# A change to a kernel

A Trainium2 kernel in Tile. Each change is traced through the code before it is run; then its result is given, and at the end why.

## The inputs

The reference program's inputs, by name, type and shape:

~~~text
x: float32 [16, 256, 320]
ctx_2048: float32 [16, 256, 512]
fside_S_0: float32 [256]
L0_xattn_Wq: float32 [320, 320]
L0_xattn_Wk: float32 [512, 320]
L0_xattn_Wv: float32 [512, 320]
L0_xattn_Wk_ip: float32 [512, 320]
L0_xattn_Wv_ip: float32 [512, 320]
L0_xattn_Wout: float32 [320, 320]
L0_xattn_bout: float32 [320]
L1_xattn_W_q: float32 [320, 320]
L1_xattn_W_k: float32 [512, 320]
L1_xattn_W_v: float32 [512, 320]
L1_xattn_W_k_ip: float32 [512, 320]
L1_xattn_W_v_ip: float32 [512, 320]
L1_xattn_W_out: float32 [320, 320]
L1_xattn_b_out: float32 [320]
~~~

## The kernel

This version passes the check below. Parts that the changes do not touch are left out, as marked.

~~~python
from contextlib import ExitStack
import concourse.bass as bass
import concourse.tile as tile
from concourse import mybir
from concourse.masks import make_identity
from concourse._compat import with_exitstack
F32 = mybir.dt.float32
FR = mybir.dt.float32r
AF = mybir.ActivationFunctionType
ALU = mybir.AluOpType
AX = mybir.AxisListType
PSUM = bass.MemoryType.PSUM
DRAM = bass.MemoryType.DRAM
B = 16
S = 256
H = 20
HP = 24
D = 16
CP = 384
E = 512
T0 = 77
NIP = 4
BI = B * NIP
T1 = S - NIP
DUP = S // 2 - NIP
SCALE = 0.25
EPS2 = 1e-24
NG = H // 4
KS0 = 127
KS1 = 50
XROW = 48
CH = H * D
SIZES = dict(RAW=2, KST=2, NP=4, NR=4, CTA=2, CTB=2, WB=4, M=2)
NS = B * NG
LEAD = 4
def RAMP(t):
    return t if t < -5 or t > 3 else (t + 5) * 0.375
PINNED = {getattr(mybir.EngineType, e) for e in ("PE",)}
BANKS = {"T": 2, "P": 1, "X": 3}
# ... lines 40 to 67 left out
):
    nc = tc.nc
    f = lambda ap: ap.bitcast(F32)
    mm = nc.tensor.matmul
    def dma(out, in_):
        return nc.sync.dma_start(*(f(ap) if ap.dtype == FR else ap for ap in (out, in_)))
    const = ctx.enter_context(tc.tile_pool(name="const", bufs=1))
    dram = ctx.enter_context(tc.tile_pool(name="dram", bufs=1, space=DRAM))
    ps = ctx.enter_context(tc.tile_pool(name="ps", bufs=2, space=PSUM))
    sb = ctx.enter_context(tc.tile_pool(name="sb", bufs=2))
    turns = []
    def bank(tag="X"):
        turn = turns.pop(0) if turns and tag == "X" else "X"
        return own(turn) if turn != "X" else ps.tile([128, 512], F32, tag=tag, name=tag, bufs=BANKS[tag])
    whole = ps.tile([128, 1024], F32, tag="S0", name="S", bufs=1)
    kept = {t: [0] + [ps.tile([128, 512], F32, tag=f"{t}{i}", name=t, bufs=1) for i in range(BANKS[t])] for t in "TP"}
    def own(tag):
        n, *ring = kept[tag]
        kept[tag][0] += 1
        return ring[n % len(ring)]
    def scores(kept=False):
        s = whole if kept else ps.tile([128, 1024], F32, tag="S", name="S", bufs=1)
        return s.rearrange("p (h t) -> p h t", h=4)
    words, slots = {"ctb": 1024, "cta": 1024, "raw": 512, "rawc": 512, "both": 2 * (S - T0), "kb": 936, "si": 256, "sp": 128, "wC": 2 * 4 * (H * D + NIP), "mt": S, "mx": 2, "tmp": (NG + 1) * 48, "kst": 4 * S, "rs": 2 * S, "P": 4 * S}, {}
    def buf(tag, shape, dtype=F32, bufs=1, name=None):
        if tag in ("wB", "wD", "vr", "raw"):
            return sb.tile(shape, dtype, tag=tag, name=name or tag, bufs=bufs)
        size = 1
        for d in shape[1:]:
            size *= d
        if tag not in slots:
            slots[tag] = [0, dtype] + [const_tile([128, max(size, words.get(tag, 0))], f"{tag}_{i}", dtype) for i in range(bufs)]
        n, kind, *ring = slots[tag]
        assert kind == dtype and len(ring) == bufs, tag
        slots[tag][0] += 1
        t = ring[n % bufs][: shape[0], :size]
        names = "abcd"[: len(shape) - 1]
        if len(names) > 1:
            t = t.rearrange(f"p ({' '.join(names)}) -> p {' '.join(names)}", **dict(zip(names, shape[1:])))
        return t
    def const_tile(shape, tag, dtype=F32):
        return const.tile(shape, dtype, tag=tag, name=tag)
    kd = [dram.tile([B // 2, 3, CH, 2, S], F32, name="kd0"), dram.tile([B, 3, CH, 1, S], F32, name="kd1")]
    vipd = dram.tile([BI, CP], F32, name="vipd")
    x1d = dram.tile([B, CP, S], F32, name="x1d")
# ... lines 113 to 115 left out
    tmask = const_tile([128, 7], "tmask")
    anchors, written = {}, [True]
    def queued(inst, *behind):
        if written[0]:
            return inst
        for other in behind or [anchors.get(inst.ins.engine)]:
            if other is not None:
                tc.add_manual_dep(
                    inst.ins, other.ins.name, mybir.DependencyInfo(mybir.DependencyClass.NoSync, mybir.DependencyReason.DATA), reason="order"
                )
        return inst
    def anchor(inst):
        anchors[inst.ins.engine] = inst
        return inst
    def halves(hi, lo, src, eng=nc.vector, loaded=False):
        order = queued if loaded else lambda inst: inst
        if len(hi.shape) != len(src.shape):
            src = src.rearrange("p (d h) -> p d h", d=D)[:, :, :H]
        order(nc.scalar.copy(hi, src))
        for i, (to, *at) in enumerate(lo if isinstance(lo, list) else [(lo,)]):
            at = (slice(None), *at)
            order((nc.gpsimd if i and loaded else eng).tensor_sub(to, src[at], f(hi)[at]))
    def rounded(w, heads=True):
        hi, last, lo = w[:, :CH], w[:, CH : CH + 64], w[:, CH + 64 :]
        if not heads:
            return hi, [(lo[:, :256], slice(0, 256)), (last, slice(256, CH))]
        view = lambda t: t.rearrange("p (d h) -> p d h", h=H)
        return view(hi), [
            (view(lo), slice(0, 13)),
            (last[:, :4], 12, slice(16, H)),
            (view(last[:, 4:]), slice(13, D)),
        ]
    def columns(s, m):
        at = m * 128 if not s else CH + 64 + m * 128
        return slice(at, at + 128)
    def rows(w, k):
        return w[k * 128 : (k + 1) * 128]
    def in_turn(parts, wait, tag="raw", eng=nc.vector, later=False):
        ahead, parts, tags = [], list(parts), tag.split()
        for i in range(len(parts) + 1):
            if len(tags) > 1:
                new = () if i else range(len(parts))
            else:
                new = range(i + 1 if i else 0, min(i + 2, len(parts)))
            if i:
                halves(*ahead.pop(0), eng, wait)
            for j in new:
                src, hi, lo = parts[j]
                raw = buf(tags[j // 2 % len(tags)], [128, 512], bufs=2)
                shape = src.shape
                raw = raw[:, : shape[1]] if len(shape) == 2 else raw.rearrange("p (k n) -> p k n", k=shape[1])
                (queued if later else lambda inst: inst)(dma(raw, src))
                ahead.append((hi, lo, raw))
            if wait:
                yield
    def weights(w_d, tag, half=None, wait=0, raw="raw"):
        n = w_d.shape[1]
        kt = w_d.shape[0] // 128
        w = buf(tag, [128, kt, 2 * CH + 4], FR)
        heads = tag != "wF"
        yield from in_turn([(rows(w_d, k)[:, : n if heads else CH], *rounded(w[:, k], heads)) for k in range(kt)], wait, raw)
        if half is not None:
            nc.vector.tensor_scalar_mul(w[:, 2, CH : 2 * CH], f(w[:, 2, CH : 2 * CH]), half)
        return lambda s, k, m: w[:, k, columns(s, m)]
    def weights_by_column(w_d, wait=0, raw="raw"):
        parts = [buf("wB", [128, 2, 4, 128], FR, bufs=SIZES["WB"]) for m in range(3)]
        src = w_d.rearrange("(k p) n -> p k n", p=128)
        yield from in_turn([(src[:, :, m * 128 : (m + 1) * 128], w[:, 0], w[:, 1]) for m, w in enumerate(parts)], wait, raw)
        return lambda s, k, m: parts[m.start // 128][:, s, k]
    def weights_by_row(w_d, wait=0, raw="raw"):
        parts = [buf("wB", [128, 2 * CH + 4], FR, bufs=SIZES["WB"]) for k in range(4)]
        yield from in_turn([(rows(w_d, k), *rounded(w)) for k, w in enumerate(parts)], wait, raw)
        return lambda s, k, m: parts[k][:, columns(s, m)]
    def prod(out, lhs, rhs, kt):
        terms = [(k, a, b) for k in range(kt) for a, b in ((0, 0), (0, 1), (1, 0))]
        first = last = None
        for i, (k, a, b) in enumerate(terms):
            last = mm(out, lhs(a, k), rhs(b, k), start=i == 0, stop=i == len(terms) - 1)
            first = first or last
        return first, last
    def prod_m(out, w, m, rhs, kt):
        if m < 2:
            prod(out, lambda s, k: w(s, k, m), rhs, kt)
            return out
        for i in range(2 * kt):
            mm(out, w(0, i // 2, 2), rhs(i % 2, i // 2), start=i == 0, stop=i == 2 * kt - 1)
        return out
    def evacuate(hi, lo, out, m):
        if m < 2:
            return halves(hi, lo, out)
        hi, lo = hi[:64], lo[:64]
        both = buf("both", list(hi.shape), bufs=2)
        nc.scalar.copy(hi, out[:64])
        nc.scalar.copy(both, out[64:])
        nc.vector.tensor_sub(out[:64], out[:64], f(hi))
        nc.vector.tensor_add(lo, out[:64], both)
    def context(b, n, wait=0):
        tiles, parts = [], []
        for k in range(0, 4, 3 - n):
            src = cT_d[:, b * S : (b + n) * S].rearrange("(k p) t -> p k t", p=128)[:, k : k + 3 - n]
            ct = buf("cta" if n == 1 or k < 2 else "ctb", [128, 2, 512], FR, bufs=SIZES["CTA" if n == 1 or k < 2 else "CTB"], name="ct")
            split = lambda t: t.rearrange("p (k t) -> p k t", t=n * S)
            parts.append((src, split(ct[:, 0]), split(ct[:, 1])))
            tiles.append(ct)
        yield from in_turn(parts, wait, "rawc raw" if b == 2 and n == 2 else "rawc", nc.gpsimd if wait and b != 2 else nc.vector, n == 2 and b > 2)
        if n == 2:
            return lambda s, k: tiles[k][:, s].rearrange("p (b t) -> p b t", b=2)
        return lambda s, k: tiles[k // 2][:, s, (k % 2) * S : (k % 2 + 1) * S]
    def split(src, neg, eng, tag):
        hl = buf(tag, [128, 5, S], FR)
        order = queued if tag == "hq" else lambda inst: inst
        order(nc.scalar.copy(hl[:, 0:3], src))
        order(eng.tensor_sub(hl[:, 3:5], src[:, 0:2], f(hl[:, 0:2])))
        order(nc.vector.scalar_tensor_tensor(hl[:, 2], f(hl[:, 2]), neg, src[:, 2], op0=ALU.mult, op1=ALU.add))
        return hl
    ct = [buf(t, [128, 2, 512], FR, bufs=2, name="ct") for t in ("cta", "cta", "ctb", "ctb")]
    ct0 = {0: lambda s, k, tiles=ct: tiles[k][:, s].rearrange("p (b t) -> p b t", b=2)}
    wkt = buf("wA", [128, 4, 2 * CH + 4], FR)
    wk0 = lambda s, k, m: wkt[:, k, columns(s, m)]
    wqt = buf("wE", [128, 3, 2 * CH + 4], FR)
    wkit = [buf("wB", [128, 2 * CH + 4], FR, bufs=SIZES["WB"]) for k in range(4)]
    wki0 = lambda s, k, m: wkit[k][:, columns(s, m)]
    x0 = buf("xq", [128, 3, S])
    wvt, wvit = buf("wC", [128, 2, 4, 320], FR), [buf("wD", [128, 2, 2, 320], FR, bufs=2) for j in range(2)]
    wv0, wvi0 = [lambda s, k: wvt[:, s, k]], [lambda s, k: wvit[k // 2][:, s, k % 2]]
    wq, wo = [lambda s, k, m: wqt[:, k, columns(s, m)]], []
# ... lines 242 to 250 left out
    qs = [const_tile([128, 4, S], f"qs{i}", FR) for i in range(SIZES["NR"])]
    ks = [const_tile([128, 4, S], f"ks{i}", FR) for i in range(SIZES["NR"])]
    V0W, V1W = 17, 22
    vr = [buf("vr", [128, 3, H * V0W + 16], bufs=3) for i in range(3)]
    vcols = lambda v, w: v[:, :, : H * w].rearrange("p t (h e) -> p t h e", e=w)
    mk = const_tile([128, 8], "mk")
    bo = const_tile([128, 2, 3], "bo")
    zone = const_tile([128, 32], "zone")
    hsn = const_tile([128, 3, 8, 2, 16], "hsn")
    def constants():
        nc.vector.memset(zone, 0.0)
        nc.vector.memset(zone[:, 21:22], 1.0)
        for i in range(SIZES["NR"]):
            nc.gpsimd.memset(f(ks[i]), 0.0)
        nc.gpsimd.memset(f(buf("q", [128, 2, 3, S], FR))[64:, :, 2], 0.0)
        for v in vr:
            nc.gpsimd.memset(v[:, :, H * V0W :], 0.0)
            nc.gpsimd.memset(vcols(v, V0W)[:, 2, :, 16], 1.0)
    def marks():
        for v in vr:
            for t in range(2):
                nc.gpsimd.tensor_copy(vcols(v, V0W)[:, t, :, 16], tmask[:, t : t + 1].to_broadcast([128, H]))
    def fields():
        ind0 = buf("nt", [128, 2, 8, 32], bufs=2, name="ind0").rearrange("p a f c -> p (a f c)")[:2, :S]
        dma(ind0, ind0_d)
        yield
        ind0r = buf("mt", [8, S], FR, name="ind0r")[:2]
        nc.scalar.copy(ind0r, ind0)
        yield
        for i in range(SIZES["NR"]):
            dma(ks[i][XROW + T0 : KS0], ind0r.unsqueeze(1).to_broadcast([2, 4, S]))
        yield
    rn = const_tile([128, BI], "rn")
    kip = const_tile([128, 2, 3, BI], "kip", FR)
    def keys_out(d, m, kst, b=slice(None)):
        rows = slice(m * 128, min(m * 128 + 128, CH))
        n = rows.stop - rows.start
        for r, s in ((slice(0, 2), 0), (slice(2, 3), 1)):
            src = kst[:n, s, b].rearrange("p b t -> p (b t)").unsqueeze(1)
            dma(d[r, rows, b].rearrange("r p b t -> p r (b t)"), src.to_broadcast([n, r.stop - r.start, src.shape[2]]))
    kts = {}
    def keys0(c):
        if c not in ct0:
# ... lines 294 to 296 left out
            get("m0t", 2 * c - 1)
            ct0[c] = yield from tiles
        ct = ct0[c]
        kt = kts[c] = buf("kb", [128, 3, 2, 2, T0 + 1], FR, name="kt")
        for m in range(3):
            kst = buf("kst", [128, 2, 2, S], FR, bufs=SIZES["KST"])
            for w, lo, hi, a, z in ((wk0, 0, T0 + 1, 0, T0), (wki0, T0 - 1, S, T0, S)):
                kp = bank()[:, : 2 * (hi - lo)].rearrange("p (b t) -> p b t", b=2)
                prod_m(kp, w, m, lambda s, k: ct(s, k)[:, :, lo:hi], 4)
                n = 64 if m == 2 else 128
                evacuate(kst[:, 0, :, a:z], kst[:, 1, :, a:z], kp[:, :, a - lo : z - lo], m)
                if a:
                    keys_out(kd[0][c], m, kst)
                else:
                    nc.gpsimd.tensor_copy(kt[:n, m, :, :, :T0], f(kst[:n, :, :, :T0]))
                yield
    def keys_first():
        ct = ct0[0]
        kst = [buf("kst", [128, 2, 2, S], FR, bufs=SIZES["KST"]) for i in range(2)]
        kst.append(buf("ho", [128, 5 * S], FR)[:, : 4 * S].rearrange("p (s b t) -> p s b t", s=2, b=2))
        kt = kts[0] = buf("kb", [128, 3, 2, 2, T0 + 1], FR, name="kt")
        nc.gpsimd.memset(f(kt), 0.0)
        out = lambda lo, hi: bank()[:, : 2 * (hi - lo)].rearrange("p (b t) -> p b t", b=2)
        kp = [out(0, T0 + 1) for m in range(3)]
        for k in range(4):
            for m in range(3):
                terms = ((0, 0), (0, 1), (1, 0))[: 3 if m < 2 else 2]
                for i, (a, c) in enumerate(terms):
                    mm(kp[m], wk0(a, k, m), ct(c, k)[:, :, : T0 + 1], start=k + i == 0, stop=k == 3 and i == len(terms) - 1)
            yield
        for m in range(3):
            n = 64 if m == 2 else 128
            evacuate(kst[m][:, 0, :, :T0], kst[m][:, 1, :, :T0], kp[m][:, :, :T0], m)
            nc.gpsimd.tensor_copy(kt[:n, m, :, :, :T0], f(kst[m][:n, :, :, :T0]))
        yield
        for m in range(3):
            kp = out(T0 - 1, S)
            prod_m(kp, wki0, m, lambda s, k: ct(s, k)[:, :, T0 - 1 : S], 4)
            evacuate(kst[m][:, 0, :, T0:], kst[m][:, 1, :, T0:], kp[:, :, 1:], m)
            keys_out(kd[0][0], m, kst[m], slice(0, 1))
            yield
        for m in range(3):
            keys_out(kd[0][0], m, kst[m], slice(1, 2))
        yield
    def values0_(b):
        ct, i = ct0[b // 2], b % 2
        V = vr[(b + 2) % 3]
        for t, (w,), lo, sc in ((0, wv0, 0, tmask[:, 0:1]), (1, wvi0, 0, tmask[:, 1:2]), (2, wvi0, 128, 1.0)):
            vp = bank()[:, :320]
            prod(vp, lambda s, k: ct(s, k)[:, i, lo : lo + 128], lambda s, k: w(s, k), 4)
            nc.scalar.activation(
                vcols(V, V0W)[:, t, :, 0:16], vp.rearrange("p (h d) -> p h d", d=D), AF.Copy, scale=sc
            )
            yield
        return V
    def tokens0(b):
        ct, i = ct0[b // 2], b % 2
        M = buf("M", [T0, 2, S], FR, bufs=SIZES["M"])
        nc.gpsimd.memset(f(M[:, :, :T0]), 0.0)
        gp = bank()
        lo = 64
        prod(gp[:T0, : S - lo], lambda s, k: ct(s, k)[:, i, :T0], lambda s, k: ct(s, k)[:, i, lo:S], 4)
        src = gp[:T0, T0 - lo : S - lo]
        nc.scalar.activation(M[:, 0, T0:], src, AF.Copy, scale=0.5)
        nc.vector.scalar_tensor_tensor(M[:, 1, T0:], src, 0.5, f(M[:, 0, T0:]), op0=ALU.mult, op1=ALU.subtract)
        yield
        return M
    w1, v1t, gmt = {}, [], []
    def weights1():
        cipn = buf("rawc", [128, 512], bufs=2, name="cipn")[:BI]
        dma(cipn, cip_d)
        hop = w1["hop"] = dram.tile([128, CP], F32, name="hop")
# ... lines 369 to 373 left out
        nc.vector.tensor_reduce(nrm, sq, axis=AX.X, op=ALU.add)
# ... lines 375 to 383 left out
        rp = bank()
# ... lines 385 to 387 left out
        raw = buf("rawc", [128, 4, BI], bufs=2, name="cipT")
# ... lines 389 to 392 left out
    def weights7():
        cip = w1["cip"]
        wki1 = yield from weights_by_row(wki1_d, 0.3, "rawc")
        for m in range(3):
            kp = prod_m(bank()[:, :BI], wki1, m, lambda s, k: cip[:, s, k], 4)
            evacuate(kip[:, 0, m], kip[:, 1, m], kp, m)
            yield
        w1["k"] = yield from weights(wk1_d, "wA", None, 0.3, "rawc")
# ... lines 401 to 403 left out
        parts = [(wv1_d[k * 128 : (k + 1) * 128], wv[:, 0, k, : H * D], wv[:, 1, k, : H * D]) for k in range(4)]
# ... lines 405 to 426 left out
    def weights2():
        wq.append((yield from weights(wq1_d, "wE", tmask[:, 3:4], 0.3, "rawc")))
    def weights4(l):
        wo.append((yield from weights((wo0_d, wo1_d)[l], "wF", tmask[:, 4:5], (0.1, 0.3)[l], "rawc")))
    def weights3():
        gm = buf("vr", [128, 3 * (H * V0W + 16)], FR, bufs=3, name="gm")
        gm = gm[:, : 7 * 128].rearrange("p (g n) -> p g n", n=128)
        nc.gpsimd.memset(f(gm), 0.0)
        gmt.append(gm)
        yield
        if len(gmt) == 2:
            one, two = [buf("rs", [128, 2 * S], bufs=2, name="one") for i in range(2)]
            w1["vb"], w1["mhalf"] = one[:, :CP], one[:, CP : CP + NG * 8]
            w1["pT"], w1["pip"] = two[:, :S], two[:, S:].rearrange("p (f c) -> p f c", c=32)
            nc.vector.memset(w1["mhalf"], -0.5)
            nc.gpsimd.memset(w1["pip"], 0.0)
    ct1, doubled = {}, {}
    def keys1(b):
        ct = ct1[b] = yield from context(b, 1, 0.3)
# ... lines 446 to 464 left out
        ct = ct1[b]
        V, G, wv = v1t[b % 2], gmt[b % 2], w1["wv"]
# ... lines 467 to 470 left out
        for t, lo, sc in ((0, 0, 1.0), (1, DUP, tm)):
# ... lines 472 to 482 left out
        for t, lo in ((0, 0), (1, DUP)):
# ... lines 484 to 509 left out
    def project(l, w, a, evac):
        terms = [(s, k, t) for k in range(2) for s, t in ((0, k), (0, 3 + k), (1, k))] + [(0, 2, 2), (1, 2, 2)]
        for m in range(3):
            pp = bank()[:, :S]
            if m < 2:
                for i, (s, k, t) in enumerate(terms):
                    mm(pp, w(s, k, m), a[:, t], start=i == 0, stop=i == len(terms) - 1)
            else:
                for t in (0, 3, 1, 4, 2):
                    mm(pp, w(0, t % 3, 2), a[:, t], start=t == 0, stop=t == 2)
            evac(m, pp)
            yield
    def queries(l, a):
        qh = buf("q", [128, 2, 3, S], FR)
        def evac(m, pp):
            evacuate(qh[:, 0, m], qh[:, 1, m], pp, m)
        qd = dram.tile([3, CH, S], F32, tag=f"qd{l}", name=f"qd{l}", bufs=2)
# ... lines 527 to 538 left out
    def stack_rows(d, g):
        return d[:, :CH].rearrange("r (d h) t -> (r d) h t", h=H)[:, 4 * g : 4 * g + 4]
    def load(src, tag, late=False):
        x = buf(tag, [128, 3, S])
        order = queued if late else lambda inst: inst
        order(dma(x, src.rearrange("(k p) t -> p k t", p=128)))
        return x
    def queries0(b):
        x = b and load(xT_d[b], "xq", b > 1 and b % 2)
        yield
        xs = split(x, tmask[:, 5:6], nc.gpsimd, "hq") if b else xs0.pop()
        yield
        return (yield from queries(0, xs))
    def semantic0(b):
        qh, qd = get("q0", b)
        NT = T0 + 1
        kt = kts[b // 2][:, :, :, b % 2]
        yield
        mh = get("m0t", b)
        tps = []
        for t in range(2):
            sf = bank()
            for k in range(3):
                qt = lambda h: qh[:, h, k, t * 128 : (t + 1) * 128]
                for h in range(2):
                    mm(sf[:, : 2 * NT].rearrange("p (s n) -> p s n", s=2), qt(h), kt[:, k], start=k + h == 0, stop=k + h == 3)
            sp = buf("sp", [128, T0], bufs=2)
            nc.scalar.copy(sp, sf[:, NT : NT + T0])
            nc.vector.tensor_add(sp, sp, sf[:, :T0])
            mz = buf("mx", [128, 2], bufs=2)
            mx, zs = mz[:, 0:1], mz[:, 1:2]
            nc.vector.tensor_reduce(mx, sp, axis=AX.X, op=ALU.max)
            nc.vector.tensor_scalar_mul(mx, mx, -SCALE)
            tps.append((sp, mx, sp, zs))
            yield
        for sp, mx, tp, zs in tps:
            nc.scalar.activation(tp, sp, AF.Exp, bias=mx, scale=SCALE, accum_out=zs)
        yield
        for sp, mx, tp, zs in tps:
            nc.vector.reciprocal(zs, zs)
            nc.scalar.activation(tp, tp, AF.Copy, scale=zs)
        yield
        tpp = bank()
        for t in range(2):
            nc.tensor.transpose(tpp[:T0, t * 128 : (t + 1) * 128], tps[t][2], ident)
        tph = buf("tph", [T0, 2, S], FR, bufs=2)
        nc.scalar.copy(tph[:, 0], tpp[:T0, :S])
        nc.vector.tensor_sub(tph[:, 1], tpp[:T0, :S], f(tph[:, 0]))
        yield
        rs = buf("rs", [128, 2, S], bufs=2)
        rp = bank().rearrange("p (t q) -> p t q", t=2)
        for t in range(2):
            mm(rp[:, t], mh[:, 0, t * 128 : (t + 1) * 128], tph[:, 1], start=True, stop=False)
            mm(rp[:, t], mh[:, 1, t * 128 : (t + 1) * 128], tph[:, 0], start=False, stop=True)
        nc.scalar.activation(rs, rp, AF.Exp, scale=SCALE)
        yield
        return qd, tph, rs, mh
    QK, P, W, R = {}, {}, {}, {}
    def stacks0(k, parts="KQTM"):
        b, g = divmod(k, NG)
        Q, K = QK[k] = qs[k % SIZES["NR"]], ks[k % SIZES["NR"]]
        for part in parts:
            if part == "K":
                anchor(dma(K[0:XROW], stack_rows(kd[0][b // 2][:, :, b % 2], g)))
            elif part == "Q":
                dma(Q[0:XROW], stack_rows(get("q0", b)[1], g))
            elif g < SIZES["NR"]:
                tph, mh = get("s0", b)[1::2] if part == "T" else (None, get("m0t", b))
                if part == "T":
                    dma(Q[XROW : XROW + T0], tph[:, 0:1].to_broadcast([T0, 4, S]))
                else:
                    dma(K[XROW : XROW + T0, :, T0:], mh[:, 0:1, T0:].to_broadcast([T0, 4, S - T0]))
    def stacks1(k):
        b, g = divmod(k - NS, NG)
        n = 2 * SIZES["NR"]
        i = ((NS - SIZES["NR"]) % SIZES["NR"]) * 2 + (k - NS) % n
        Q, K = QK[k] = [x[i // 2 % SIZES["NR"]][:, 2 * (i % 2) : 2 * (i % 2) + 2] for x in (qs, ks)]
        get("k1", b)
        qd = get("o1", b)
        for u in range(2):
            rows = slice(64 * u, 64 * u + XROW)
            hs = slice(2 * u, 2 * u + 2)
            if k - NS < n:
                dma(K[64 * u + XROW : 64 * u + KS1], w1["ind"])
            dma(K[rows], stack_rows(kd[1][b][:, :, 0], g)[:, hs])
            dma(Q[rows], stack_rows(qd, g)[:, hs])
    maxes, issues = {}, {}
    def score0(k, t):
        Q, K = QK[k]
        if t == 0:
            maxes[k] = buf("mn", [128, 2, 4, 2], FR, bufs=2)
        mn = maxes[k]
        sp = scores(True)
        for h in range(4):
            mm(sp[:, h], Q[: XROW + T0, h, t * 128 : (t + 1) * 128], K[: XROW + T0, h], start=True, stop=True)
        nc.vector.tensor_reduce(mn[:, t, :, 0], sp[:, :, :T0], axis=AX.X, op=ALU.max)
        anchor(nc.vector.tensor_reduce(mn[:, t, :, 1], sp[:, :, T0:], axis=AX.X, op=ALU.max))
    def maxima0(k, queue=nc.scalar):
        Q, mn = QK[k][0], maxes[k]
        mp = bank()
        for t in range(2):
            mm(mp[:8, t * 128 : (t + 1) * 128], mn[:, t].rearrange("p h a -> p (h a)"), ident_r, start=True, stop=True)
        mt = buf("mt", [8, S], FR)
        nc.scalar.copy(mt, mp[:8, :S])
        for h in range(4):
            issues[k] = queue.dma_start(f(Q[XROW + T0 : KS0, h]), f(mt[2 * h : 2 * h + 2]))
    def turned0(k, t):
        rs = get("s0", k // NG)[2]
        Q, K = QK[k]
# ... lines 648 to 660 left out
    def attend0(k):
        b, g = divmod(k, NG)
        v, pv = get("v0", b), own("P")
        for vt in range(3):
            values0(k, pv, v, vt)
        settle0(b, g, pv)
# ... lines 667 to 678 left out
        yield 1.0
    def values0(k, pv, v, vt):
        t, o = ((0, 0), (0, S), (1, S))[vt]
        for s in range(4):
            h = V0W * (4 * (k % NG) + s)
            mm(
                pv[32 * s : 32 * s + 32, o : o + S],
                v[:, vt, h : h + 32],
                P[k, s // 2][:, t, s % 2],
                start=vt < 2,
                stop=vt != 1,
            )
# ... lines 691 to 697 left out
        tmp = buf("tmp", [128, 2, 8, 16], bufs=2)
# ... lines 699 to 703 left out
    def gather(l, b):
        n = l * B + b - 1
        while n >= 0 and ("taken", n) not in results:
            step((f"c{n // B}", n % B))
        hT = buf("hT", [128, 3, S])
        for p in range(3):
            nc.vector.transpose(hT[:, p], hsn[:, p].rearrange("p f r d -> p (f r d)"))
        results["gathered", l, b] = hT
        return hT
    def finish(l, b, hT, resid, extra=None):
        if extra is not None:
            yield from extra(hT)
# ... lines 716 to 721 left out
        def evac(m, pp):
            n = 128 if m < 2 else 64
            nc.vector.scalar_tensor_tensor(
                y[:n, m], pp[:n], bo[:n, l, m : m + 1], resid[:n, m], op0=ALU.add, op1=ALU.add
            )
            if m == 2:
                nc.vector.tensor_add(y[:64, 2], y[:64, 2], pp[64:])
                if l == 0:
                    nc.scalar.copy(y[64:, 2], y[:64, 2])
        yield from project(l, wo[l], hh, evac)
        return y
    image = {}
    def image_scores(k, t, sp):
        b, g = divmod(k - NS, NG)
        if (g, t) == (0, 0):
            image[b] = buf("sq", [128, 2, 4, NG * NIP], bufs=2)
        sq = image[b]
        nc.vector.tensor_copy(sq[:, t, :, NIP * g : NIP * (g + 1)], sp[:, :, T1:S])
        if (g, t) == (NG - 1, 1):
            sd = dram.tile([128, 2, 4, NG * NIP], F32, tag="sd", name="sd", bufs=2)
            dma(sd, sq)
            later(0.6, lambda: image_out(b, sd))
    def image_out(b, sd):
        si = image[b] = buf("si", [128, 8, NG * NIP], bufs=3)
        for s in range(4):
            for u in range(2):
                dma(si[32 * s : 32 * s + 32, 4 * u : 4 * u + 4], sd[:, u, s].rearrange("(a r) x -> r a x", r=32))
# ... lines 749 to 755 left out
        def turned():
            for j in range(2):
                for u in range(2):
                    rows = slice(64 * u, 64 * u + KS1)
                    mm(st[u][:, j], c[1][rows, j, lo : lo + 128], c[0][rows, j], start=True, stop=True)
        def plain():
            for j in range(2):
                for u in range(2):
                    rows = slice(64 * u, 64 * u + XROW)
                    mm(sp[:, 2 * u + j], a[0][rows, j, t * 128 : (t + 1) * 128], a[1][rows, j], start=True, stop=True)
            image_scores(k + 2, t, sp)
            anchor(nc.vector.tensor_reduce(maxes[k + 2][:, t], sp[:, :, :T1], axis=AX.X, op=ALU.max))
# ... lines 768 to 778 left out
    def maxima1(k):
        Q, mn = QK[k][0], maxes[k]
        mp = bank()
        for t in range(2):
            mm(mp[:4, t * 128 : (t + 1) * 128], mn[:, t], ident_r, start=True, stop=True)
        mt = buf("mt", [8, S], FR)[:4].unsqueeze(1)
        nc.scalar.copy(mt[:, 0], mp[:4, :S])
        for u in range(2):
            nc.scalar.dma_start(
                f(Q[64 * u + XROW : 64 * u + KS1]), f(mt[2 * u : 2 * u + 2].to_broadcast([2, 2, S]))
            )
    def rounded1(k, u):
        R[k, u] = buf("ctb", [128, 2, 2, S], FR, bufs=SIZES["CTB"], name="ph")
        W[k, u] = buf("wB", [128, 2, 2, S], bufs=SIZES["WB"], name="wt")
        for t in range(2):
            nc.scalar.activation(R[k, u][:, t], P[k, u][:, t], AF.Copy, scale=0.5)
            anchor(nc.gpsimd.tensor_sub(W[k, u][:, t], P[k, u][:, t], f(R[k, u][:, t])))
    blocks = (((0, 0), (2, 1), (4, 0), (5, 1)), ((1, 0), (3, 1), (6, 1)))
    def norm1(k, u, n):
        gm = get("t1", k // NG - B)[1]
        yp = bank().rearrange("p (h t) -> p h t", h=2)
        for i, (gb, kt) in enumerate(blocks[n]):
            mm(yp, gm[:, gb], R[k, u][:, kt], start=i == 0, stop=i == len(blocks[n]) - 1)
        nc.vector.tensor_mul(W[k, u][:, n], yp, W[k, u][:, n])
    def attend1(k):
        pv = bank("P")
        ours, before = k < 2 * NS, k > NS
# ... lines 806 to 847 left out
    def settle1(k, pv):
# ... lines 849 to 866 left out
        if g == NG - 1:
            nc.gpsimd.tensor_copy(hn[:, 2, :, 1], hn[:, 2, :, 0])
            later(0.4, lambda: gather(1, b))
    def image_softmax(b, lo=0, hi=NG):
        gs, n = slice(lo, hi), hi - lo
        nt, si = norms[b][:, gs], image[b]
# ... lines 873 to 889 left out
        nc.vector.tensor_reduce(m4, a, axis=AX.X, op=ALU.max)
# ... lines 891 to 893 left out
        nc.scalar.activation(a, a, AF.Exp, scale=SCALE)
        yield
        z4 = small(1, "z4")
        nc.vector.tensor_reduce(z4, a, axis=AX.X, op=ALU.add)
# ... lines 898 to 911 left out
    def close1(b):
        hT, (pT, bd) = results["gathered", 1, b], get("i1", b)
        def extra(hT):
            for p in range(3):
                ip = bank()[:, :S]
                mm(ip, bd[:, p * 128 : (p + 1) * 128], pT, start=True, stop=True)
                nc.vector.tensor_add(hT[:, p], hT[:, p], ip)
                yield
        y = yield from finish(1, b, hT, load(x1d[b], "xc"), extra)
        dma(out_d[b].rearrange("(k p) t -> p k t", p=128), y)
    def close0(b):
        x1 = yield from finish(0, b, results["gathered", 0, b], resid0.pop() if b == 0 else load(xT_d[b], "xc"))
        dma(x1d[b].rearrange("(k p) t -> p k t", p=128), x1)
    def open1(b):
        x = load(x1d[b], "xq")
        yield
        xs = split(x, tmask[:, 5:6], nc.gpsimd, "hq")
        yield
        get("w2")
        qh, qd = yield from queries(1, xs)
        return qd
    results, tasks, clock, delayed = {}, {}, [-99.0], []
    def task(key, times, make, *needs):
        tasks[key] = [times, 0, make, needs, len(tasks)]
    def step(key):
        t = tasks[key]
        if callable(t[2]):
            for n in t[3]:
                get(*n)
            t[2] = t[2]()
        try:
            next(t[2])
            t[1] += 1
        except StopIteration as e:
            results[key] = e.value
            del tasks[key]
    def get(*key):
        while key not in results:
            step(key)
        return results[key]
    def when(key):
        times, i, _, _, n = tasks[key]
        return times[min(i, len(times) - 1)], n
    def later(slots, make):
        delayed.append((clock[0] + slots, make))
    def fill(now):
        clock[0] = now
        for x in sorted(delayed, key=lambda x: x[0]):
            if x[0] <= now:
                delayed.remove(x)
                x[1]()
        while tasks:
            key = min(tasks, key=when)
            if when(key)[0] > now:
                break
            step(key)
    def shifted(n, *times):
        return [RAMP(n + t) for t in times]
    resid0 = []
    FIRST = {"k0": [-1, 0.2, 0.6, 0.6, 1, 1.2, 1.6, 1.6, 2, 2.2, 2.6], "s0": [-1, -1, -1, -1, -1, 0.2, 0.6]}
    for c in range(B // 2):
        n, k = 10 * c, [("k0", c)] if c else []
        task(("k0", c), FIRST["k0"] if c == 1 else shifted(n, -14.4, -13.3, -13, -12.4, -12, -11.4, -10.8, -9.8, -9.4, -9, -8.4), (lambda c=c: keys0(c)) if c else keys_first,
             *([("w4", 0)] if c > 1 else []))
        task(("q0", 2 * c), shifted(n, -11.8, -11, -10, -9, -8), lambda b=2 * c: queries0(b))
        task(("q0", 2 * c + 1), shifted(n, -5.4, -4, -3, -2.8, -2), lambda b=2 * c + 1: queries0(b))
        task(("m0t", 2 * c), shifted(n, -7.4), lambda b=2 * c: tokens0(b), *k)
        task(("m0t", 2 * c + 1), shifted(n, -4.8), lambda b=2 * c + 1: tokens0(b), *k)
        task(("v0", 2 * c), shifted(n, -7, -5.4, -5), lambda b=2 * c: values0_(b), *k)
        task(("v0", 2 * c + 1), shifted(n, -4, -3.8, -3.4), lambda b=2 * c + 1: values0_(b), *k)
        for b, t in ((2 * c, (-7.4, -6.4, -6, -5.4, -5, -4.4, -3.4)), (2 * c + 1, (-2.4, -1.8, -1.4, -1, -0.8, 0, 1.2))):
            task(("s0", b), FIRST["s0"] if b == 1 else shifted(n, *t), lambda b=b: semantic0(b), ("q0", b), ("m0t", b))
            task(("c0", b), shifted(5 * b, *((6, 7.6, 8, 8.2) if b % 2 == 0 else (6, 7.2, 8.2, 9.2) if b < B - 1 else (7, 7.67, 8, 8.67))), lambda b=b: close0(b), ("gathered", 0, b), ("w4", 0))
    for b in range(B):
        n = NS + 5 * b
        task(("k1", b), shifted(n, -7, -6.67, -6.33, -5.67, -5, -4.67), lambda b=b: keys1(b), ("w2",), *([("grams", b - 1)] if b else []), *([("w4", 1)] if b > 2 else []))
        task(("t1", b), shifted(n, -3.67, -3, -2.67, -2.33, -1.67), lambda b=b: tokens1(b), ("k1", b), ("w3", b % 2))
        task(("o1", b), shifted(n, -8.33, -7.67, -6.67, -5.33, -4.33, -4), lambda b=b: open1(b), ("w7",), ("c0", b), *([("o1", b - 1)] if b else []))
# ... lines 990 to 1002 left out
    def stacks(k):
        if 0 <= k < 2 * NS:
            (stacks0 if k < NS else stacks1)(k)
    def ahead(k, t):
        if k < NS:
            score0(k, t)
        else:
            both1(k - 2, t)
    def maxima(k):
        if k < 2 * NS:
            (maxima0 if k < NS else maxima1)(k)
    xs0 = []
    def begin():
        parts = lambda *keys: [step(key) for key in keys if key in tasks]
        k0, q0, s0, m0, v0 = [(t, 0) for t in ("k0", "q0", "s0", "m0t", "v0")]
        k1, q1, s1, m1, v1 = [(t, 1) for t in ("k0", "q0", "s0", "m0t", "v0")]
        landed = {}
        places = [buf("rs", [128, 2, S], bufs=2).rearrange("p t q -> p (t q)") for i in range(2)]
        xc = buf("xc", [128, 3, S]).rearrange("p k t -> p (k t)")
        places += [xc[:, :320], xc[:, 320:]]
        def land(*names):
            for n in names:
                src, hi, lo, tag = first[n]
                raw = places.pop(0) if tag is None else buf(tag, [128, 512], bufs=SIZES["NP"] if tag == "P" else 2)
                raw = landed[n] = raw[:, : src.shape[1]]
                dma(raw, src)
        def high(*names):
            for n in names:
                nc.scalar.copy(first[n][1], view(n))
        def low(*names, eng=nc.vector):
            for n in names:
                lo = first[n][2]
                for to, *at in lo if isinstance(lo, list) else [(lo,)]:
                    at = (slice(None), *at)
                    eng.tensor_sub(to, view(n)[at], f(first[n][1])[at])
        def view(n):
            src, hi = landed[n], first[n][1]
            return src if len(hi.shape) == len(src.shape) else src.rearrange("p (d h) -> p d h", d=D)[:, :, :H]
# ... lines 1041 to 1149 left out
_ORDER = [
# ... lines 1151 to 1155 left out
def _layout(np, inputs):
    a = {k: np.asarray(v) for k, v in inputs.items()}
    x, c = a["x"], a["ctx_2048"]
    def cols_dh(w):
        w = w.reshape(w.shape[0], H, D).transpose(0, 2, 1)
        return np.pad(w, ((0, 0), (0, 0), (0, HP - H))).reshape(w.shape[0], CP)
    def twice(w, axis):
        return np.concatenate([w, np.take(w, range(256, 320), axis)], axis)
    def by_slot(w):
        w = w.reshape(NG, 4, D, -1)
        w = np.concatenate([w, w[-1:]])
        return w.reshape(3, 2, 4, D, -1).transpose(0, 2, 1, 3, 4).reshape(CP, -1)
    def bias(v):
        return twice(v, 0).reshape(3, 128).T
    p = np.arange(128)
    t = np.arange(S)
    o = {
# ... lines 1173 to 1176 left out
        "mk": np.tile(a["fside_S_0"].reshape(8, 32).T, (4, 1)),
# ... lines 1178 to 1200 left out
def kernel(**inputs):
# ... lines 1202 to 1206 left out
    for name, a in zip(_ORDER, _layout(_np, inputs)):
        arrays[f"in_{name}_dram"] = a
        args.append(nc.dram_tensor(f"in_{name}_dram", a.shape, F32, kind="ExternalInput").ap())
    args.append(nc.dram_tensor("out_0_dram", (B, CP, S), F32, kind="ExternalOutput").ap())
# ... lines 1211 to 1216 left out
~~~

## The check

Each version is built for the chip and then run in the instruction-level simulator with its race detector on. The run must end, and the outputs must be finite and agree with the reference within bounds. A version can fail by a data race, a semaphore race, a deadlock, NaN or inf, wrong values, a read of memory that it has not written, or a refusal by the build. The simulator fills memory that was never written with NaN and refuses most reads of bytes that still belong to an earlier tile. Tile gives a tile its slot at its first write; tiles of one tag take their slots in the order in which the code first writes them, while other ready work may be reordered; a deadlock over slots is found when the kernel is built. The race detector takes semaphore waits and drains, with what follows from them, as order. Queue order serves between TensorE's matmuls and transposes, except in the row-tile case below; on another engine it does not order a compute instruction's write after an earlier compute instruction's read, whatever the distance. It also counts as data races, when nothing orders them, two engines on one PSUM bank and 32-partition quadrant, reads included; two matmuls from different row tiles of one tiling mode into one bank and quadrant; and two Pool instructions in which different Q7 cores both read or both write the same 16 partitions, the cores being counted from each operand's start partition. A wait on an engine's compute instruction covers its earlier compute instructions. Most reads of SBUF or PSUM bytes last written under another tensor's name are refused, padding included.

## Change 1, to the kernel above

~~~diff
--- before.py
+++ after.py
@@ -22,6 +22,10 @@
 NIP = 4
 BI = B * NIP
 T1 = S - NIP
+LI = S - T0
+IB, TA = 205, 384
+TB, TE = TA + T0, TA + 2 * T0
+CW = TB + 128
 DUP = S // 2 - NIP
 SCALE = 0.25
 EPS2 = 1e-24
@@ -88,7 +92,7 @@
     def scores(kept=False):
         s = whole if kept else ps.tile([128, 1024], F32, tag="S", name="S", bufs=1)
         return s.rearrange("p (h t) -> p h t", h=4)
-    words, slots = {"ctb": 1024, "cta": 1024, "raw": 512, "rawc": 512, "both": 2 * (S - T0), "kb": 936, "si": 256, "sp": 128, "wC": 2 * 4 * (H * D + NIP), "mt": S, "mx": 2, "tmp": (NG + 1) * 48, "kst": 4 * S, "rs": 2 * S, "P": 4 * S}, {}
+    words, slots = {"ctb": 2 * CW, "cta": 2 * CW, "raw": TE, "rawc": TE, "both": 2 * (S - T0), "kb": 936, "si": 256, "sp": 128, "wC": 2 * 4 * (H * D + NIP), "mt": S, "mx": 2, "tmp": (NG + 1) * 48, "kst": 4 * S, "rs": 2 * S, "P": 4 * S}, {}
     def buf(tag, shape, dtype=F32, bufs=1, name=None):
         if tag in ("wB", "wD", "vr", "raw"):
             return sb.tile(shape, dtype, tag=tag, name=name or tag, bufs=bufs)
@@ -161,10 +165,17 @@
                 halves(*ahead.pop(0), eng, wait)
             for j in new:
                 src, hi, lo = parts[j]
-                raw = buf(tags[j // 2 % len(tags)], [128, 512], bufs=2)
-                shape = src.shape
-                raw = raw[:, : shape[1]] if len(shape) == 2 else raw.rearrange("p (k n) -> p k n", k=shape[1])
-                (queued if later else lambda inst: inst)(dma(raw, src))
+                raw = buf(tags[j // 2 % len(tags)], [128, TE], bufs=2)
+                pieces = src if isinstance(src, list) else [(lambda raw: raw, src)]
+                if isinstance(src, list):
+                    raw = raw[:, :TE]
+                    if tags[j // 2 % len(tags)] == "raw":
+                        nc.vector.memset(raw[:, LI:IB], 0.0)
+                else:
+                    shape = src.shape
+                    raw = raw[:, : shape[1]] if len(shape) == 2 else raw[:, : shape[1] * shape[2]].rearrange("p (k n) -> p k n", k=shape[1])
+                for to, piece in pieces:
+                    (queued if later else lambda inst: inst)(dma(to(raw), piece))
                 ahead.append((hi, lo, raw))
             if wait:
                 yield
@@ -209,17 +220,30 @@
         nc.scalar.copy(both, out[64:])
         nc.vector.tensor_sub(out[:64], out[:64], f(hi))
         nc.vector.tensor_add(lo, out[:64], both)
+    def pair(a, start, stride, n):
+        (row, rows), (step, _) = a.ap
+        return type(a)(a.tensor, a.offset + start * step, [[row, rows], [stride * step, 2], [step, n]])
+    def turned_round(b):
+        return b > 1 and b % 2 == 0
+    def text_image(b):
+        return (slice(LI, S), slice(0, LI)) if turned_round(b) else (slice(0, T0), slice(T0, S))
     def context(b, n, wait=0):
         tiles, parts = [], []
         for k in range(0, 4, 3 - n):
-            src = cT_d[:, b * S : (b + n) * S].rearrange("(k p) t -> p k t", p=128)[:, k : k + 3 - n]
-            ct = buf("cta" if n == 1 or k < 2 else "ctb", [128, 2, 512], FR, bufs=SIZES["CTA" if n == 1 or k < 2 else "CTB"], name="ct")
-            split = lambda t: t.rearrange("p (k t) -> p k t", t=n * S)
-            parts.append((src, split(ct[:, 0]), split(ct[:, 1])))
+            ct = buf("cta" if n == 1 or k < 2 else "ctb", [128, 2, 512 if n == 1 else CW], FR, bufs=SIZES["CTA" if n == 1 or k < 2 else "CTB"], name="ct")
+            if n == 2:
+                row = cT_d[k * 128 : (k + 1) * 128, b * S : (b + 2) * S].rearrange("p (b t) -> p b t", b=2)
+                to = lambda raw: (pair(raw, 0, IB, LI), raw[:, TA:TE].rearrange("p (b t) -> p b t", b=2))
+                src = [(lambda raw: to(raw)[0], row[:, :, T0:]), (lambda raw: to(raw)[1], row[:, :, :T0])]
+                parts.append((src, ct[:, 0, :TE], ct[:, 1, :TE]))
+            else:
+                src = cT_d[:, b * S : (b + n) * S].rearrange("(k p) t -> p k t", p=128)[:, k : k + 2]
+                split = lambda t: t.rearrange("p (k t) -> p k t", t=S)
+                parts.append((src, split(ct[:, 0]), split(ct[:, 1])))
             tiles.append(ct)
         yield from in_turn(parts, wait, "rawc raw" if b == 2 and n == 2 else "rawc", nc.gpsimd if wait and b != 2 else nc.vector, n == 2 and b > 2)
         if n == 2:
-            return lambda s, k: tiles[k][:, s].rearrange("p (b t) -> p b t", b=2)
+            return lambda s, k: tiles[k][:, s]
         return lambda s, k: tiles[k // 2][:, s, (k % 2) * S : (k % 2 + 1) * S]
     def split(src, neg, eng, tag):
         hl = buf(tag, [128, 5, S], FR)
@@ -228,8 +252,10 @@
         order(eng.tensor_sub(hl[:, 3:5], src[:, 0:2], f(hl[:, 0:2])))
         order(nc.vector.scalar_tensor_tensor(hl[:, 2], f(hl[:, 2]), neg, src[:, 2], op0=ALU.mult, op1=ALU.add))
         return hl
-    ct = [buf(t, [128, 2, 512], FR, bufs=2, name="ct") for t in ("cta", "cta", "ctb", "ctb")]
-    ct0 = {0: lambda s, k, tiles=ct: tiles[k][:, s].rearrange("p (b t) -> p b t", b=2)}
+    ct = [buf(t, [128, 2 * CW], FR, bufs=2, name="ct") for t in ("cta", "cta", "ctb", "ctb")]
+    slack = [t[:, 4 * S :] for t in ct]
+    ct = [t[:, : 4 * S].rearrange("p (s t) -> p s t", s=2) for t in ct]
+    ct0 = {0: lambda s, k, tiles=ct: tiles[k][:, s]}
     wkt = buf("wA", [128, 4, 2 * CH + 4], FR)
     wk0 = lambda s, k, m: wkt[:, k, columns(s, m)]
     wqt = buf("wE", [128, 3, 2 * CH + 4], FR)
@@ -257,11 +283,15 @@
     bo = const_tile([128, 2, 3], "bo")
     zone = const_tile([128, 32], "zone")
     hsn = const_tile([128, 3, 8, 2, 16], "hsn")
+    smask = const_tile([128, 2], "smask")
     def constants():
         nc.vector.memset(zone, 0.0)
         nc.vector.memset(zone[:, 21:22], 1.0)
-        for i in range(SIZES["NR"]):
-            nc.gpsimd.memset(f(ks[i]), 0.0)
+        for t in slack:
+            nc.gpsimd.memset(f(t), 0.0)
+        for i in range(2):
+            nc.gpsimd.memset(smask[:, i : i + 1], float(i))
+            nc.gpsimd.memset(smask[: 128 - T0, i : i + 1], float(1 - i))
         nc.gpsimd.memset(f(buf("q", [128, 2, 3, S], FR))[64:, :, 2], 0.0)
         for v in vr:
             nc.gpsimd.memset(v[:, :, H * V0W :], 0.0)
@@ -270,6 +300,7 @@
         for v in vr:
             for t in range(2):
                 nc.gpsimd.tensor_copy(vcols(v, V0W)[:, t, :, 16], tmask[:, t : t + 1].to_broadcast([128, H]))
+    fused = []
     def fields():
         ind0 = buf("nt", [128, 2, 8, 32], bufs=2, name="ind0").rearrange("p a f c -> p (a f c)")[:2, :S]
         dma(ind0, ind0_d)
@@ -277,8 +308,9 @@
         ind0r = buf("mt", [8, S], FR, name="ind0r")[:2]
         nc.scalar.copy(ind0r, ind0)
         yield
-        for i in range(SIZES["NR"]):
-            dma(ks[i][XROW + T0 : KS0], ind0r.unsqueeze(1).to_broadcast([2, 4, S]))
+        for i in range(2):
+            fused.append(buf("M", [T0 + 2, 2, S], FR, bufs=SIZES["M"]))
+            dma(fused[i][T0:, 0], ind0r)
         yield
     rn = const_tile([128, BI], "rn")
     kip = const_tile([128, 2, 3, BI], "kip", FR)
@@ -300,18 +332,21 @@
         kt = kts[c] = buf("kb", [128, 3, 2, 2, T0 + 1], FR, name="kt")
         for m in range(3):
             kst = buf("kst", [128, 2, 2, S], FR, bufs=SIZES["KST"])
-            for w, lo, hi, a, z in ((wk0, 0, T0 + 1, 0, T0), (wki0, T0 - 1, S, T0, S)):
-                kp = bank()[:, : 2 * (hi - lo)].rearrange("p (b t) -> p b t", b=2)
-                prod_m(kp, w, m, lambda s, k: ct(s, k)[:, :, lo:hi], 4)
-                n = 64 if m == 2 else 128
-                evacuate(kst[:, 0, :, a:z], kst[:, 1, :, a:z], kp[:, :, a - lo : z - lo], m)
-                if a:
-                    keys_out(kd[0][c], m, kst)
-                else:
-                    nc.gpsimd.tensor_copy(kt[:n, m, :, :, :T0], f(kst[:n, :, :, :T0]))
-                yield
+            flat = lambda s: kst[:, s].rearrange("p b t -> p (b t)")
+            n = 64 if m == 2 else 128
+            kp = prod_m(bank()[:, : 2 * T0], wk0, m, lambda s, k: ct(s, k)[:, TA:TE], 4)
+            text = slice(LI, LI + 2 * T0)
+            evacuate(flat(0)[:, text], flat(1)[:, text], kp, m)
+            for i in range(2):
+                nc.gpsimd.tensor_copy(kt[:n, m, i, :, :T0], f(flat(i)[:n, text]).rearrange("p (b t) -> p b t", b=2))
+            yield
+            kp = bank()[:, : 2 * LI + 2]
+            prod_m(kp.rearrange("p (b t) -> p b t", b=2), wki0, m, lambda s, k: pair(ct(s, k), 0, IB - 1, LI + 1), 4)
+            evacuate(pair(flat(0), 0, S + T0, LI), pair(flat(1), 0, S + T0, LI), pair(kp, 0, LI + 2, LI), m)
+            keys_out(kd[0][c], m, kst)
+            yield
     def keys_first():
-        ct = ct0[0]
+        ct = lambda s, k: ct0[0](s, k).rearrange("p (b t) -> p b t", b=2)
         kst = [buf("kst", [128, 2, 2, S], FR, bufs=SIZES["KST"]) for i in range(2)]
         kst.append(buf("ho", [128, 5 * S], FR)[:, : 4 * S].rearrange("p (s b t) -> p s b t", s=2, b=2))
         kt = kts[0] = buf("kb", [128, 3, 2, 2, T0 + 1], FR, name="kt")
@@ -341,24 +376,54 @@
     def values0_(b):
         ct, i = ct0[b // 2], b % 2
         V = vr[(b + 2) % 3]
-        for t, (w,), lo, sc in ((0, wv0, 0, tmask[:, 0:1]), (1, wvi0, 0, tmask[:, 1:2]), (2, wvi0, 128, 1.0)):
+        def product(w, at, *to):
             vp = bank()[:, :320]
-            prod(vp, lambda s, k: ct(s, k)[:, i, lo : lo + 128], lambda s, k: w(s, k), 4)
-            nc.scalar.activation(
-                vcols(V, V0W)[:, t, :, 0:16], vp.rearrange("p (h d) -> p h d", d=D), AF.Copy, scale=sc
+            prod(vp, lambda s, k: ct(s, k)[:, at : at + 128], lambda s, k: w[0](s, k), 4)
+            for v, t, sc in to:
+                nc.scalar.activation(
+                    vcols(v, V0W)[:, t, :, 0:16], vp.rearrange("p (h d) -> p h d", d=D), AF.Copy, scale=sc
+                )
+        def mark(t, sc):
+            if b > 1:
+                nc.gpsimd.tensor_copy(vcols(V, V0W)[:, t, :, 16], sc.to_broadcast([128, H]))
+        if turned_round(b):
+            masks = smask[:, 1:2], smask[:, 0:1]
+        else:
+            masks = tmask[:, 0:1], tmask[:, 1:2]
+        mixed, whole = (i * S, i * S + 128) if b < 2 else ((TA - 128 + T0, 0), (TB, S))[i]
+        mark(0, masks[0])
+        product(wv0, mixed, (V, 0, masks[0]))
+        yield
+        if b < 2:
+            product(wvi0, mixed, (V, 1, masks[1]))
+            yield
+        mark(1, masks[1])
+        product(wvi0, whole, (V, 2, 1.0))
+        yield
+        if turned_round(b):
+            product(
+                wvi0,
+                128,
+                (V, 1, masks[1]),
+                (vr[(b + 3) % 3], 1, tmask[:, 1:2]),
             )
             yield
         return V
     def tokens0(b):
         ct, i = ct0[b // 2], b % 2
-        M = buf("M", [T0, 2, S], FR, bufs=SIZES["M"])
-        nc.gpsimd.memset(f(M[:, :, :T0]), 0.0)
+        text, image = text_image(b)
+        M = buf("M", [T0 + 2, 2, S], FR, bufs=SIZES["M"])
+        if b == 2:
+            for to, at in ((text, slice(0, T0)), (image, slice(T0, S))):
+                dma(M[T0:, 0, to], fused[1][T0:, 0, at])
+        nc.gpsimd.memset(f(M[:T0, :, text]), 0.0)
         gp = bank()
-        lo = 64
-        prod(gp[:T0, : S - lo], lambda s, k: ct(s, k)[:, i, :T0], lambda s, k: ct(s, k)[:, i, lo:S], 4)
-        src = gp[:T0, T0 - lo : S - lo]
-        nc.scalar.activation(M[:, 0, T0:], src, AF.Copy, scale=0.5)
-        nc.vector.scalar_tensor_tensor(M[:, 1, T0:], src, 0.5, f(M[:, 0, T0:]), op0=ALU.mult, op1=ALU.subtract)
+        rows, lo = (i * S, i * S + 64) if b < 2 else ((TA, 0), (TB, S - 64))[i]
+        prod(gp[:T0, : S - 64], lambda s, k: ct(s, k)[:, rows : rows + T0], lambda s, k: ct(s, k)[:, lo : lo + S - 64], 4)
+        at = 0 if turned_round(b) else T0 - 64
+        src = gp[:T0, at : at + LI]
+        nc.scalar.activation(M[:T0, 0, image], src, AF.Copy, scale=0.5)
+        nc.vector.scalar_tensor_tensor(M[:T0, 1, image], src, 0.5, f(M[:T0, 0, image]), op0=ALU.mult, op1=ALU.subtract)
         yield
         return M
     w1, v1t, gmt = {}, [], []
@@ -588,8 +653,8 @@
         rs = buf("rs", [128, 2, S], bufs=2)
         rp = bank().rearrange("p (t q) -> p t q", t=2)
         for t in range(2):
-            mm(rp[:, t], mh[:, 0, t * 128 : (t + 1) * 128], tph[:, 1], start=True, stop=False)
-            mm(rp[:, t], mh[:, 1, t * 128 : (t + 1) * 128], tph[:, 0], start=False, stop=True)
+            mm(rp[:, t], mh[:T0, 0, t * 128 : (t + 1) * 128], tph[:, 1], start=True, stop=False)
+            mm(rp[:, t], mh[:T0, 1, t * 128 : (t + 1) * 128], tph[:, 0], start=False, stop=True)
         nc.scalar.activation(rs, rp, AF.Exp, scale=SCALE)
         yield
         return qd, tph, rs, mh
@@ -607,7 +672,7 @@
                 if part == "T":
                     dma(Q[XROW : XROW + T0], tph[:, 0:1].to_broadcast([T0, 4, S]))
                 else:
-                    dma(K[XROW : XROW + T0, :, T0:], mh[:, 0:1, T0:].to_broadcast([T0, 4, S - T0]))
+                    dma(K[XROW : XROW + T0 + 2], mh[:, 0:1].to_broadcast([T0 + 2, 4, S]))
     def stacks1(k):
         b, g = divmod(k - NS, NG)
         n = 2 * SIZES["NR"]
@@ -631,8 +696,9 @@
         sp = scores(True)
         for h in range(4):
             mm(sp[:, h], Q[: XROW + T0, h, t * 128 : (t + 1) * 128], K[: XROW + T0, h], start=True, stop=True)
-        nc.vector.tensor_reduce(mn[:, t, :, 0], sp[:, :, :T0], axis=AX.X, op=ALU.max)
-        anchor(nc.vector.tensor_reduce(mn[:, t, :, 1], sp[:, :, T0:], axis=AX.X, op=ALU.max))
+        text, image = text_image(k // NG)
+        nc.vector.tensor_reduce(mn[:, t, :, 0], sp[:, :, text], axis=AX.X, op=ALU.max)
+        anchor(nc.vector.tensor_reduce(mn[:, t, :, 1], sp[:, :, image], axis=AX.X, op=ALU.max))
     def maxima0(k, queue=nc.scalar):
         Q, mn = QK[k][0], maxes[k]
         mp = bank()
@@ -679,6 +745,8 @@
         yield 1.0
     def values0(k, pv, v, vt):
         t, o = ((0, 0), (0, S), (1, S))[vt]
+        if turned_round(k // NG):
+            t = 1 - t
         for s in range(4):
             h = V0W * (4 * (k % NG) + s)
             mm(
@@ -977,8 +1045,8 @@
         task(("q0", 2 * c + 1), shifted(n, -5.4, -4, -3, -2.8, -2), lambda b=2 * c + 1: queries0(b))
         task(("m0t", 2 * c), shifted(n, -7.4), lambda b=2 * c: tokens0(b), *k)
         task(("m0t", 2 * c + 1), shifted(n, -4.8), lambda b=2 * c + 1: tokens0(b), *k)
-        task(("v0", 2 * c), shifted(n, -7, -5.4, -5), lambda b=2 * c: values0_(b), *k)
-        task(("v0", 2 * c + 1), shifted(n, -4, -3.8, -3.4), lambda b=2 * c + 1: values0_(b), *k)
+        task(("v0", 2 * c), shifted(n, -7, -5.4, -4.4), lambda b=2 * c: values0_(b), *k)
+        task(("v0", 2 * c + 1), shifted(n, -4, -3.4), lambda b=2 * c + 1: values0_(b), *k)
         for b, t in ((2 * c, (-7.4, -6.4, -6, -5.4, -5, -4.4, -3.4)), (2 * c + 1, (-2.4, -1.8, -1.4, -1, -0.8, 0, 1.2))):
             task(("s0", b), FIRST["s0"] if b == 1 else shifted(n, *t), lambda b=b: semantic0(b), ("q0", b), ("m0t", b))
             task(("c0", b), shifted(5 * b, *((6, 7.6, 8, 8.2) if b % 2 == 0 else (6, 7.2, 8.2, 9.2) if b < B - 1 else (7, 7.67, 8, 8.67))), lambda b=b: close0(b), ("gathered", 0, b), ("w4", 0))
@@ -1023,7 +1091,7 @@
         def land(*names):
             for n in names:
                 src, hi, lo, tag = first[n]
-                raw = places.pop(0) if tag is None else buf(tag, [128, 512], bufs=SIZES["NP"] if tag == "P" else 2)
+                raw = places.pop(0) if tag is None else buf(tag, [128, 512 if tag == "P" else TE], bufs=SIZES["NP"] if tag == "P" else 2)
                 raw = landed[n] = raw[:, : src.shape[1]]
                 dma(raw, src)
         def high(*names):
~~~

### Trace

1. Hunks in order.
- Constants: `LI`=179, `IB`=205, `TA`=384, `TB`=461, `TE`=538, `CW`=589.
- `words`: `cta`/`ctb` slots grow to 1178 words, `rawc` to 538.
- `in_turn`: `raw` is [128, 538]. A list source gives two DMAs, and columns 179:205 are zeroed only when the tag is `raw`.
- `pair`, `turned_round`, `text_image`: a two-block access pattern and a swapped column order for even b ≥ 2.
- `context`, n=2: packed layout, with `halves` over `[:TE]`.
- `ct`, `slack`, `smask`, `constants`: slot tails are zeroed, and the `ks` memset is removed.
- `fields`: indicator rows move to `M` rows 77:79.
- `keys0`, `keys_first`, `values0_`, `tokens0`: new column indices, `mark`, and a shared values product.
- `semantic0`, `stacks0`, `score0`, `values0`: `mh[:T0]`, a 79-row DMA into K, swapped slices.
- Task times, and `land` width.

2. Packed layout in `raw`. `pair(raw, 0, IB, LI)` writes 0:179 and 205:384. `raw[:, TA:TE]` writes 384:461 and 461:538. Columns 179:205 get no DMA. `halves` reads all of `[:TE]` through `nc.scalar.copy(hi, src)` and `tensor_sub`, so the gap needs a writer.

3. Gap under tag `raw`. This is an `sb.tile`, a fresh tile each time, and `nc.vector.memset(raw[:, LI:IB], 0.0)` writes the gap. For b=2 the tags are `rawc raw`, so j=0,1 take `rawc` and j=2,3 take `raw`. All four are allocated at i=0, two per tag with bufs=2, so no slot cycle forms.

4. Gap under tag `rawc`. No memset applies. The ring is two persistent tiles `rawc_0` and `rawc_1` of 538 words, under one name each. Were columns 179:205 of both written before context(2)? The printed `rawc` users are `weights4` (384 or 320 columns from column 0), `weights1`, and `land` with `raw[:, :src.shape[1]]`. `weights4(0)` has kt=3, so it would touch both slots beyond column 205, but `k0` needs `("w4", 0)` only for c > 1. For c=1 the slots depend on `first` and `begin`. The `first` table and the calls in `begin` are left out. For c ≥ 2 the stale gap is finite weight data under the same name. The narrower `cipT` use writes 256 words, which also spans the gap.

5. Does the gap reach a result?
- `keys0` image rhs, `pair(ct, 0, IB-1, LI+1)`: columns 0:180 and 204:384. PSUM columns 179 and 180 come from gap columns 179 and 204. `pair(kp, 0, LI+2, LI)` reads 0:179 and 181:360 and skips both.
- `tokens0`, i=0: rhs 0:192, and `src` takes 0:179. For i=1: rhs 192:384, at=13, which starts at column 205.
- `values0_`, `product(wvi0, 128, ...)`: lhs 128:256. Rows 0:51 are image 128..178 of the even batch, rows 51:77 are the gap, rows 77:128 are image 0..50 of the odd batch. Both masks zero rows 51:77 by `scale`. A finite gap gives zero; an unwritten gap would already be caught at `halves`.

6. Tails of `ct`. The new view puts s=0 at words 0:589 and s=1 at 589:1178, and `halves` writes 0:538 and 589:1127. The odd-batch `mixed` = TB reads 461:589. For s=0, words 538:589 were written by pair 0's layout, where s=1 covers 512:1024 and `prod` reads every k. For s=1, words 1127:1178 lie in `slack` (1024:1178), which `constants` zeroes. The views share the slot tile's name. Rows 77:128 are masked by `tmask[:, 0:1]`. These reads are covered.

7. `keys0` text. Output width is 154, rhs 384:538. `flat[:, 179:333]` puts even-batch text at 179:256 (turned) and odd-batch text at 256:333, which is its 0:77. The image blocks land at 0:179 and 333:512, with stride `S + T0` = 333. All 512 columns are written before `keys_out`. In `kt[:n, m, i, :, :T0]` the index i is the hi/lo axis, matching `kst[:n, s, b]`. For m=2, `both` has shape [64, 2, 179] = 358 words, equal to `words["both"]`. `pair` keeps dim 0 as `[row, rows]`, and its strides stay within the row, as the Trainium skill page "SBUF — State Buffer" requires of later dims. Moving widths 154, 2×180 and 192 fit a bank.

8. Values for a turned batch. Keys are image 0..178, then text. Key tile 0 is image 0..127: `whole`=0 into V slot 2, and t = 1−1 = 0. Key tile 1 is image 128..178 in rows 0:51 and text in rows 51:128. `mixed` = 333 reads 333:461, so text (384:461) falls in rows 51:128. `smask[:, 1]` is 0 on rows :51 and 1 after; `smask[:, 0]` is the reverse. This matches masks[0] for text and masks[1] for image. For the odd batch, `whole`=256 reads 256:384, image 51..178, which are tokens 128..255. The `smask` memsets start at partition 0, with each Q7 core on its own partitions, and Tile adds the write-after-write wait.

9. The early write to `vr[(b + 3) % 3]` = `vr[b % 3]`. This buffer belongs to batch b−2, since (b−2+2)%3 = b%3. It must be written after `attend0` of batch b−2 is traced. Batch b−2 = 2c−2 covers k = 10c−10 .. 10c−6. The times are −7, −5.4, −4.4, so the third step runs at 10c−4.4; previously the odd batch first wrote this buffer at 10c−4. For c=1, `RAMP(5.6)`=5.6, against k=4 as the last group of batch 0. The moved time suggests a chosen margin, but `slot0` is left out. The ones-column of slot 1 is written later by `mark(1, ...)` of the odd batch.

10. `M` ring. `fields` takes slots 0 and 1 and writes rows 77:79 of plane 0. `tokens0` then takes slot b%2 if the calls go in order. At b=2, slot 0 gets the turned indicators from `fused[1]` and keeps them for every later even batch; slot 1 stays plain. Rows :77 are fully written by the memset (text) and the activation and subtraction (image). `mh[:, 0:1]` reads 79 rows of plane 0 only. The DMA for batch 0 needs `fields` traced before `stacks0` "M"; that order lies in `begin`. The b=2 overwrite of slot 0 comes at time 2.6. `LEAD`=4 points to batch 0's M stacks for g ≤ 3 coming earlier, though the calling lines are left out.

11. Removed `ks` memset. Layer 0: K rows 0:48 come from `stack_rows`, and rows 48:127 across all 256 columns come from `M` for g < 4. The g=4 group reuses the buffer of g=0 of the same batch, so its orientation agrees. Layer 1 reads rows 64u..64u+50, all written in `stacks1`. No printed read touches row 127, given `KS0`=127. `rs` follows `mh` columns, so it is turned consistently with K.

12. Space. Growth per partition is 4×154×4 = 2464 bytes for `cta`/`ctb`, 416 bytes for `raw`/`rawc`, and 8 bytes (padded) for `smask`. The total cannot be formed from the printed lines.

13. Weighing. No printed line gives a certain fault. The riskiest new access is `halves` reading `rawc` columns 179:205 in context(2). For c ≥ 2 the need `("w4", 0)` closes it. For c=1 it rests on `land` having filled both `rawc` slots, and `land`'s width was adjusted to `TE` for such tags. Ranked after it: an SBUF overflow at build, then the timing of the `vr[b % 3]` write. The forecast is a pass.

Verdict before the run: it passes the check (chance of passing: 62 in 100).

### Result

The version passed the check.

## Why change 1 passed

A near version read memory that it had not written, or went out of bounds:

~~~text
RuntimeError: Attempt to read data for sbuf tensor raw_621 (id: 76) accessed memory that's potentially conflicting with
  - raw_232 (line 98, id: 61)
~~~

From that version to this one:

~~~diff
--- before.py
+++ after.py
@@ -170,4 +170,6 @@
                 if isinstance(src, list):
                     raw = raw[:, :TE]
+                    if tags[j // 2 % len(tags)] == "raw":
+                        nc.vector.memset(raw[:, LI:IB], 0.0)
                 else:
                     shape = src.shape
~~~

The packed layout leaves a gap. `pair(raw, 0, IB, LI)` fills columns 0:179 and 205:384, and `raw[:, TA:TE]` fills 384:538. No DMA writes the 26 columns 179:205, yet `halves` reads all of `raw[:, :TE]`.

For `b == 2 and n == 2` the tags are `"rawc raw"`, so parts 2 and 3 take tag `raw`. For that tag `buf` returns `sb.tile(...)`, a new tile in a reused slot. The check refuses most reads of bytes that still belong to an earlier tile. The near version's message shows this: `raw_621` conflicts with `raw_232`, an earlier tile of the same tag. The refused read is likely `nc.scalar.copy(hi, src)`. The line `nc.vector.memset(raw[:, LI:IB], 0.0)` makes the new tile the writer of the gap.

Before the change, the DMA filled the whole view that `halves` read.

Tag `rawc` needs no memset. Its slots are `const_tile`s that keep one name, so earlier data in the gap is readable. For pair 1 the printed lines do not settle which earlier writer filled it, and the pass shows the gap was written.

The gap is kept out of results: `pair(kp, 0, LI + 2, LI)` skips PSUM columns 179 and 180, `src` in `tokens0` leaves out the gap's columns, and `smask[:, 0:1]` zeroes rows from 51 on in the turned batch's copy; the odd batch's copy rests on `tmask[:, 1:2]`, whose contents are left out. Whether stale bytes would harm a chip run without the memset: not run.

The trace in hindsight. Step 3 decided it: a fresh `raw` tile, with the memset closing the gap. Step 13 ranked the `rawc` gap as riskiest; the near version failed on tag `raw`.

False: step 4, "`weights4` (384 or 320 columns"; its tag is always `"wF"`, so it loads `CH` = 320 columns. Step 10, "comes at time 2.6"; `shifted` applies `RAMP`, giving (2.6 + 5) × 0.375 = 2.85. Step 4's list of the printed `rawc` users is also false by omission: `weights2`, `weights7` and `context` itself use that tag too.

Resting on left-out lines, among others: step 4 (`first`, `begin`), steps 5 and 6 (contents of `tmask`), step 9 (`slot0`), step 10 (`begin`), step 11 (`turned0`).

For the simulator, the pass settles the `rawc` gap for c=1, SBUF space, and the timing of the early `vr` write.

To carry over. When a DMA layout leaves a hole inside the range that a later copy reads whole, check for each buffer tag whether the tile is newly allocated or a persistent slot; a newly allocated tile needs its own write over the hole before the read.
